# A change to a kernel

A Trainium2 kernel in Tile for eight cores. Each change is traced through the code before it is run; then its result is given, and at the end why.

## The reference

~~~python
import numpy as np
import jax
import jax.numpy as jnp
def _softmax(x, axis=-1):
    return jax.nn.softmax(x, axis=axis)
def _gelu(x):
    return jax.nn.gelu(x, approximate=True)
def _silu(x):
    return jax.nn.silu(x)
def _sigmoid(x):
    return jax.nn.sigmoid(x)
def _layernorm(x, axis=-1, eps=1e-05):
    m = jnp.mean(x, axis=axis, keepdims=True)
    v = jnp.var(x, axis=axis, keepdims=True)
    return (x - m) / jnp.sqrt(v + eps)
def _scatter_add(tgt, idx, src, axis=0):
    return tgt.at[idx].add(src)
def _segment_sum(src, seg, n):
    return jax.ops.segment_sum(src, seg, n)
kernel_name = 'mk_adj_resnorm_d1_adj_r2_d3861d'
def setup_float32(seed: int=0):
    np.random.seed(seed)
    _w = jnp.asarray
    def _rec_inputs():
        import jax
        import jax.numpy as jnp
        _gk = jax.random.key(0)
        x = 7.22e-05 + 1 * jax.random.normal(jax.random.fold_in(_gk, 1), (32, 256, 128), jnp.float32)
        _w = (1.0 + jnp.arange(256, dtype=jnp.float32)) ** (-0.5)
        _w = _w / _w.mean()
        _pij = jnp.clip(0.015625 * _w[:, None] * _w[None, :], 0.0, 1.0)
        _a = jax.random.uniform(jax.random.fold_in(_gk, 2), (32, 256, 256)) < _pij
        _a = jnp.logical_or(_a, jnp.swapaxes(_a, -1, -2))
        _a = jnp.logical_or(_a, jnp.eye(256, dtype=bool))
        _af = _a.astype(jnp.float32)
        adj = _af
        return (x, adj)
    x, adj = _rec_inputs()
    def _L0_gnn_setup():
        import jax, jax.numpy as jnp
        import numpy as np
        from jax import lax
        DIM = 128
        EPS = 1e-05
        def _bn(h, g, b, m, v):
            scale = g / jnp.sqrt(v + EPS)
            return h * scale[None, :, None] + (b - m * scale)[None, :, None]
        def _conv1d(h, w, pad):
            return lax.conv_general_dilated(h, w, window_strides=(1,), padding=[(pad, pad)], dimension_numbers=('NCH', 'OIH', 'NCH'))
        key = jax.random.key(0)
        ks = jax.random.split(key, 16)
        bs, n, d = (16, 1024, DIM)
        s = 0.05
        return {'x': jax.random.normal(ks[0], (bs, n, d), jnp.float32), 'mask': jnp.ones((bs, n, n), jnp.float32), 'w_se': jax.random.normal(ks[1], (3, d), jnp.float32) * s, 'b_se': jnp.zeros((3,), jnp.float32), 'conv1_w': jax.random.normal(ks[2], (d, d, 1), jnp.float32) * s, 'bn1_g': jnp.ones((d,), jnp.float32), 'bn1_b': jnp.zeros((d,), jnp.float32), 'bn1_m': jnp.zeros((d,), jnp.float32), 'bn1_v': jnp.ones((d,), jnp.float32), 'conv2_w': jax.random.normal(ks[3], (d, d, 17), jnp.float32) * s, 'bn2_g': jnp.ones((d,), jnp.float32), 'bn2_b': jnp.zeros((d,), jnp.float32), 'bn2_m': jnp.zeros((d,), jnp.float32), 'bn2_v': jnp.ones((d,), jnp.float32), 'w_msg': jax.random.normal(ks[4], (d, d), jnp.float32) * s, 'b_msg': jnp.zeros((d,), jnp.float32), 'w_ih': jax.random.normal(ks[5], (3 * d, 2 * d), jnp.float32) * s, 'b_ih': jnp.zeros((3 * d,), jnp.float32), 'w_hh': jax.random.normal(ks[6], (3 * d, d), jnp.float32) * s, 'b_hh': jnp.zeros((3 * d,), jnp.float32)}
    _L0_gnn_all = _L0_gnn_setup()
    _L0_gnn_in = {k: v for k, v in _L0_gnn_all.items() if k in ('w_se', 'b_se', 'conv1_w', 'bn1_g', 'bn1_b', 'bn1_m', 'bn1_v', 'conv2_w', 'bn2_g', 'bn2_b', 'bn2_m', 'bn2_v', 'w_msg', 'b_msg', 'w_ih', 'b_ih', 'w_hh', 'b_hh')}
    del _L0_gnn_all
    return {'x': x, 'adj': adj, 'L0_gnn_w_se': _L0_gnn_in['w_se'], 'L0_gnn_b_se': _L0_gnn_in['b_se'], 'L0_gnn_conv1_w': _L0_gnn_in['conv1_w'], 'L0_gnn_bn1_g': _L0_gnn_in['bn1_g'], 'L0_gnn_bn1_b': _L0_gnn_in['bn1_b'], 'L0_gnn_bn1_m': _L0_gnn_in['bn1_m'], 'L0_gnn_bn1_v': _L0_gnn_in['bn1_v'], 'L0_gnn_conv2_w': _L0_gnn_in['conv2_w'], 'L0_gnn_bn2_g': _L0_gnn_in['bn2_g'], 'L0_gnn_bn2_b': _L0_gnn_in['bn2_b'], 'L0_gnn_bn2_m': _L0_gnn_in['bn2_m'], 'L0_gnn_bn2_v': _L0_gnn_in['bn2_v'], 'L0_gnn_w_msg': _L0_gnn_in['w_msg'], 'L0_gnn_b_msg': _L0_gnn_in['b_msg'], 'L0_gnn_w_ih': _L0_gnn_in['w_ih'], 'L0_gnn_b_ih': _L0_gnn_in['b_ih'], 'L0_gnn_w_hh': _L0_gnn_in['w_hh'], 'L0_gnn_b_hh': _L0_gnn_in['b_hh']}
def reference_float32(x, adj, L0_gnn_w_se, L0_gnn_b_se, L0_gnn_conv1_w, L0_gnn_bn1_g, L0_gnn_bn1_b, L0_gnn_bn1_m, L0_gnn_bn1_v, L0_gnn_conv2_w, L0_gnn_bn2_g, L0_gnn_bn2_b, L0_gnn_bn2_m, L0_gnn_bn2_v, L0_gnn_w_msg, L0_gnn_b_msg, L0_gnn_w_ih, L0_gnn_b_ih, L0_gnn_w_hh, L0_gnn_b_hh):
    import jax
    import jax.numpy as jnp
    def _L0_gnn_ref(x, mask, w_se, b_se, conv1_w, bn1_g, bn1_b, bn1_m, bn1_v, conv2_w, bn2_g, bn2_b, bn2_m, bn2_v, w_msg, b_msg, w_ih, b_ih, w_hh, b_hh):
        import jax, jax.numpy as jnp
        import numpy as np
        from jax import lax
        DIM = 128
        EPS = 1e-05
        def _bn(h, g, b, m, v):
            scale = g / jnp.sqrt(v + EPS)
            return h * scale[None, :, None] + (b - m * scale)[None, :, None]
        def _conv1d(h, w, pad):
            return lax.conv_general_dilated(h, w, window_strides=(1,), padding=[(pad, pad)], dimension_numbers=('NCH', 'OIH', 'NCH'))
        d = x.shape[-1]
        xc = jnp.transpose(x, (0, 2, 1))
        h = _bn(_conv1d(xc, conv1_w, 0), bn1_g, bn1_b, bn1_m, bn1_v)
        h = jax.nn.relu(h)
        h = _bn(_conv1d(h, conv2_w, 8), bn2_g, bn2_b, bn2_m, bn2_v)
        x_conv = jnp.transpose(jax.nn.relu(h + xc), (0, 2, 1))
        s = x @ w_se.T + b_se
        sq = jnp.sum(s * s, axis=-1)
        dist = sq[:, :, None] + sq[:, None, :] - 2.0 * jnp.einsum('bnd,bmd->bnm', s, s)
        A = jnp.exp(-dist) * mask
        msg = jax.nn.relu(x @ w_msg.T + b_msg)
        x_nmp = jnp.einsum('bnm,bmd->bnd', A, msg)
        x_in = jnp.concatenate([x_conv, x_nmp], axis=-1)
        gi = x_in @ w_ih.T + b_ih
        gh = x @ w_hh.T + b_hh
        gi_r, gi_z, gi_n = (gi[..., :d], gi[..., d:2 * d], gi[..., 2 * d:])
        gh_r, gh_z, gh_n = (gh[..., :d], gh[..., d:2 * d], gh[..., 2 * d:])
        r = jax.nn.sigmoid(gi_r + gh_r)
        z = jax.nn.sigmoid(gi_z + gh_z)
        nn_ = jnp.tanh(gi_n + r * gh_n)
        return (1.0 - z) * nn_ + z * x
    x = _layernorm(x + _L0_gnn_ref(x, adj, L0_gnn_w_se, L0_gnn_b_se, L0_gnn_conv1_w, L0_gnn_bn1_g, L0_gnn_bn1_b, L0_gnn_bn1_m, L0_gnn_bn1_v, L0_gnn_conv2_w, L0_gnn_bn2_g, L0_gnn_bn2_b, L0_gnn_bn2_m, L0_gnn_bn2_v, L0_gnn_w_msg, L0_gnn_b_msg, L0_gnn_w_ih, L0_gnn_b_ih, L0_gnn_w_hh, L0_gnn_b_hh), axis=-1)
    return x
_drawn_inputs = setup_float32
def setup_float32(seed=0):
    import zlib
    import numpy as np
    out = dict(_drawn_inputs(seed))
    spreads = {'L0_gnn_b_se': (0.0, 2.0),
     'L0_gnn_bn1_g': (1.0, 0.6),
     'L0_gnn_bn1_b': (0.0, 0.462),
     'L0_gnn_bn1_m': (0.0, 0.418),
     'L0_gnn_bn1_v': (1.0, 0.6),
     'L0_gnn_bn2_g': (1.0, 0.6),
     'L0_gnn_bn2_b': (0.0, 0.7),
     'L0_gnn_bn2_m': (0.0, 0.644),
     'L0_gnn_bn2_v': (1.0, 0.6),
     'L0_gnn_b_msg': (0.0, 0.278),
     'L0_gnn_b_ih': (0.0, 0.295),
     'L0_gnn_b_hh': (0.0, 0.371)}
    factors = {}
    for name, (base, spread) in spreads.items():
        noise = np.random.default_rng([zlib.crc32(name.encode()), seed]).standard_normal(out[name].shape)
        drawn = base * np.exp(spread * noise) if base else spread * noise
        out[name] = jnp.asarray(drawn.astype(out[name].dtype))
    for name, factor in factors.items():
        out[name] = (out[name] * factor).astype(out[name].dtype)
    return out
def setup_inputs():
    return {k: jnp.asarray(v).astype(jnp.bfloat16) for k, v in setup_float32(0).items()}
def reference(**inputs):
    out = reference_float32(**{k: v.astype(jnp.float32) for k, v in inputs.items()})
    return jax.tree.map(lambda v: v.astype(jnp.bfloat16), out)
~~~

## The kernel

This version passes the check below.

~~~python
import concourse.bass as bass
import concourse.tile as tile
from concourse import mybir
from concourse.libnrt import PhysicalAddress, get_dma_mask_from_physical, logical_to_physical_core_id
from concourse.masks import make_identity
ACT = mybir.ActivationFunctionType
ALU = mybir.AluOpType
AX = mybir.AxisListType
BF = mybir.dt.bfloat16
F32 = mybir.dt.float32
I32 = mybir.dt.int32
NB, N, D, TAPS = 4, 256, 128, 17
T = NB * N
EPS = 1e-5
def input_shard_spec():
    eight = ("core_a", "core_b", "hbm")
    return {"x": (eight, None, None), "adj": (eight, None, None)}
def kernel(tc, ins, outs):
    nc = tc.nc
    I = {k.replace("L0_gnn_", ""): v for k, v in ins.items()}
    out = outs[0]
    ET = mybir.EngineType
    with (
        tc.sbuf_pool(name="sb", bufs=1) as P,
        tc.tile_pool(name="ps", bufs=1, space=bass.MemoryType.PSUM) as PS,
        nc.allow_non_contiguous_dma("bias columns"),
    ):
        y = P.tile([128, NB, 2, D], BF, name="y")
        gather = [P.tile([128, 8, 2 * D], BF, name=f"gather{b}") for b in range(NB)]
        with tc.manual_schedule(engines={ET.PE, ET.Activation, ET.DVE, ET.Pool, ET.SP}):
            nc.vector.memset(gather[3][:], 0.0)
            compute(tc, nc, I, P, PS, y, gather, out)
def compute(tc, nc, I, P, PS, y, gather, out):
    V = nc.vector
    col = lambda a: a.rearrange("(g p) -> p g", p=128)
    cb = P.tile([128, 16], BF, name="cb")
    xT = P.tile([128, T], BF, name="xT")
    nc.sync.dma_start_transpose(xT[:], I["x"].rearrange("b n d -> (b n) d"))
    wse3 = P.tile([128, 3], BF, name="wse3")
    nc.scalar.dma_start(out=wse3[:], in_=I["w_se"].rearrange("c d -> d c"))
    w2 = P.tile([128, D, TAPS], BF, name="w2")
    nc.scalar.dma_start(out=w2[:, 0:64, :], in_=I["conv2_w"][:, 0:64, :])
    nc.scalar.dma_start(out=cb[:, 6:7], in_=col(I["bn1_b"]))
    nc.scalar.dma_start(out=w2[:, 64:128, :], in_=I["conv2_w"][:, 64:128, :])
    ri = P.tile([128, 1], I32, name="ri")
    nc.gpsimd.iota(ri[:], [[0, 1]], base=0, channel_multiplier=1)
    nc.gpsimd.dma_start(out=cb[:, 0:1], in_=col(I["bn1_v"]))
    nc.gpsimd.dma_start(out=cb[:, 2:3], in_=col(I["bn1_g"]))
    nc.gpsimd.dma_start(out=cb[:, 4:5], in_=col(I["bn1_m"]))
    ident = P.tile([128, 128], BF, name="ident")
    make_identity(nc, ident[:])
    nc.gpsimd.dma_start(out=cb[:, 1:2], in_=col(I["bn2_v"]))
    w1T = P.tile([128, D], BF, name="w1T")
    nc.sync.dma_start_transpose(w1T[:], I["conv1_w"].rearrange("o i k -> o (i k)"))
    nc.sync.dma_start(out=cb[:, 5:6], in_=col(I["bn2_m"]))
    nc.sync.dma_start(out=cb[:, 7:8], in_=col(I["bn2_b"]))
    nc.sync.dma_start(out=cb[:, 3:4], in_=col(I["bn2_g"]))
    bmsg = P.tile([128, D], BF, name="bmsg")
    nc.sync.dma_start(out=bmsg[:], in_=I["b_msg"].rearrange("(r d) -> r d", r=1).broadcast_to([128, D]))
    wmT = P.tile([128, D], BF, name="wmT")
    nc.sync.dma_start_transpose(wmT[:], I["w_msg"][:, :])
    adjT = P.tile([128, 2, NB * N], BF, name="adjT")
    nc.sync.dma_start_transpose(adjT[:], I["adj"].rearrange("b n m -> (b n) m"))
    wa = P.tile([1, 1], F32, name="wa")
    nc.scalar.activation(wa[:], ident[0:1, 0:1], ACT.Exp)
    whT = P.tile([128, 3 * D], BF, name="whT")
    nc.sync.dma_start_transpose(whT[:], I["w_hh"][:, :])
    wiT = P.tile([128, 2, 3 * D], BF, name="wiT")
    nc.sync.dma_start_transpose(wiT[:], I["w_ih"][:, :])
    nc.sync.dma_start(out=cb[:, 8:11], in_=col(I["b_ih"]))
    nc.sync.dma_start(out=cb[:, 11:14], in_=col(I["b_hh"]))
    warm = P.tile([128, 512], BF, name="warm")
    V.memset(warm[:], -1.0)
    ones = P.tile([128, 128], BF, name="ones")
    nc.gpsimd.memset(ones[:], 1.0)
    mhalf = P.tile([128, 2], F32, name="mhalf")
    nc.gpsimd.memset(mhalf[:], -0.5)
    leps = P.tile([128, 1], F32, name="leps")
    nc.gpsimd.memset(leps[:], (EPS / D) ** 0.5)
    eps = P.tile([128, 1], F32, name="eps")
    nc.gpsimd.memset(eps[:], EPS)
    wp = PS.tile([128, 512], F32, name="wp", tag="c", bufs=2)
    def spin(n, cols=512):
        for _ in range(n):
            nc.tensor.matmul(wp[:, 0:cols], warm[:, 0:128], warm[:, 0:cols], start=True, stop=True)
    spin(6)
    rm = P.tile([128, 1], I32, name="rm")
    V.tensor_single_scalar(rm[:], ri[:], 31, op=ALU.bitwise_and)
    rf = P.tile([128, 1], F32, name="rf")
    V.tensor_copy(rf[:], rm[:])
    K = P.tile([128, 16], F32, name="K")
    kc = lambda i: K[:, i : i + 1]
    isS, g2, g5, g8, g11, neg, loN, cN, t1, cM, oneM, isS2 = [kc(i) for i in range(12)]
    V.tensor_single_scalar(isS, rf[:], 2.5, op=ALU.is_lt)
    V.tensor_single_scalar(g2, rf[:], 2.5, op=ALU.is_gt)
    V.tensor_single_scalar(g5, rf[:], 5.5, op=ALU.is_gt)
    V.tensor_single_scalar(g8, rf[:], 8.5, op=ALU.is_gt)
    V.tensor_single_scalar(g11, rf[:], 11.5, op=ALU.is_gt)
    V.tensor_scalar(neg, isS, 1.0, None, op0=ALU.subtract)
    V.tensor_sub(loN, g5, g8)
    V.tensor_sub(oneM, g2, g8)
    V.tensor_scalar(isS2, isS, 2.0, None, op0=ALU.mult)
    V.scalar_tensor_tensor(t1, g5, -1.0, loN, op0=ALU.mult, op1=ALU.subtract)
    V.tensor_scalar(cN, t1, 1.0, None, op0=ALU.add)
    V.scalar_tensor_tensor(t1, g11, -2.0, g8, op0=ALU.mult, op1=ALU.add)
    V.tensor_add(cM, t1, isS2)
    b1 = P.tile([128, 1], F32, name="b1")
    wS = P.tile([128, 11, 3], BF, name="wS")
    V.tensor_copy(wS[:], wse3[:].unsqueeze(1).broadcast_to([128, 11, 3]))
    wSf = wS[:].rearrange("p a c -> p (a c)")
    sp = PS.tile([128, N], F32, name="sp", tag="g", bufs=4)
    for b in range(NB):
        nc.tensor.matmul(sp[32 * b : 32 * b + 32, :], wSf[:, 0:32], xT[:, b * N : (b + 1) * N], start=True, stop=True)
    ve = P.tile([128, 2], F32, name="ve")
    rs = P.tile([128, 2], F32, name="rs")
    sc = P.tile([128, 2], F32, name="sc")
    bb = P.tile([128, 2], F32, name="bb")
    def bn_scale(i):
        k = slice(i, i + 1)
        nc.gpsimd.tensor_scalar(ve[:, k], cb[:, k], EPS, None, op0=ALU.add)
        nc.gpsimd.tensor_tensor(rs[:, k], ve[:, k], mhalf[:, k], op=ALU.pow)
        nc.gpsimd.tensor_mul(sc[:, k], cb[:, 2 + i : 3 + i], rs[:, k])
    bn_scale(0)
    nc.gpsimd.tensor_mul(b1[:], cb[:, 4:5], sc[:, 0:1])
    nc.gpsimd.tensor_sub(b1[:], cb[:, 6:7], b1[:])
    cen = P.tile([128, 128], BF, name="cen")
    V.tensor_scalar(cen[:], ident[:], -1.0 / D, None, op0=ALU.add)
    cen2 = P.tile([128, 128], BF, name="cen2")
    V.tensor_scalar(cen2[:], cen[:], 2.0, None, op0=ALU.mult)
    cenm = P.tile([128, 128], BF, name="cenm")
    V.tensor_scalar(cenm[:], cen[:], -1.0, None, op0=ALU.mult)
    h = P.tile([128, NB, 2, N // 2], BF, name="h")
    hp = []
    for i in range(2):
        p = PS.tile([128, 512], F32, name="p1", tag="g", bufs=4)
        nc.tensor.matmul(p[:], w1T[:], xT[:, i * 512 : (i + 1) * 512], start=True, stop=True)
        hp.append(p)
    def conv1_out(i):
        nc.scalar.activation(h[:, 2 * i : 2 * i + 2].rearrange("p b c j -> p b j c"), hp[i][:].rearrange("p (b j c) -> p b j c", b=2, c=2), ACT.Relu, bias=b1[:], scale=sc[:, 0:1])
    conv1_out(0)
    sb = P.tile([128, N], BF, name="sbf")
    V.tensor_copy(sb[:], sp[:])
    u = P.tile([128, N], BF, name="u")
    V.tensor_scalar(u[:], sb[:], neg, isS, op0=ALU.mult, op1=ALU.add)
    pq = P.tile([128, N], F32, name="pq")
    V.tensor_mul(pq[:], u[:], sb[:])
    fh = P.tile([128, N], BF, name="fh")
    tn = P.tile([128, N], F32, name="tn")
    tm = P.tile([128, N], F32, name="tm")
    V.tensor_copy(fh[:], pq[:])
    nc.gpsimd.tensor_scalar(tn[:], pq[:], loN, g8, op0=ALU.mult, op1=ALU.add)
    nc.gpsimd.tensor_scalar(tm[:], pq[:], g11, oneM, op0=ALU.mult, op1=ALU.add)
    bn_scale(1)
    nc.gpsimd.tensor_mul(bb[:, 1:2], cb[:, 5:6], sc[:, 1:2])
    nc.gpsimd.tensor_sub(bb[:, 1:2], cb[:, 7:8], bb[:, 1:2])
    gb = P.tile([128, 4], F32, name="gb")
    def gate_bias():
        nc.gpsimd.tensor_add(gb[:, 0:2], cb[:, 8:10], cb[:, 11:13])
        nc.gpsimd.tensor_scalar(gb[:, 1:2], gb[:, 1:2], -1.0, None, op0=ALU.mult)
        nc.gpsimd.tensor_copy(gb[:, 2:3], cb[:, 10:11])
        nc.gpsimd.tensor_copy(gb[:, 3:4], cb[:, 13:14])
    fn = P.tile([128, N], BF, name="fn")
    fm = P.tile([128, N], BF, name="fm")
    spin(1)
    w2T = P.tile([128, TAPS, D], BF, name="w2T")
    wP = P.tile([128, 9, D], BF, name="wP")
    wQ = P.tile([128, 9, D], BF, name="wQ")
    hs = P.tile([128, NB, N // 2], BF, name="hs")
    taps = list(range(0, TAPS, 2)) + list(range(1, TAPS, 2))
    for g, (k0, kn) in enumerate(((0, 3), (3, 3), (6, 3), (9, 4), (13, 4))):
        p = PS.tile([128, 4, D], BF, name="pw", **(dict(tag="t", bufs=2) if g < 2 else dict(tag="g", bufs=4)))
        for k in range(k0, k0 + kn):
            nc.tensor.transpose(p[:, k - k0, :], w2[:, :, taps[k]], ident[:])
        if g == 0:
            V.tensor_copy(w2T[:, k0 : k0 + kn, :], p[:, 0:kn, :])
            V.tensor_add(hs[:, 0:2], h[:, 0:2, 0, :], h[:, 0:2, 1, :])
        elif g == 2:
            V.tensor_copy(w2T[:, k0 : k0 + kn, :], p[:, 0:kn, :])
        else:
            nc.scalar.copy(w2T[:, k0 : k0 + kn, :], p[:, 0:kn, :])
    conv1_out(1)
    V.scalar_tensor_tensor(fn[:], fh[:], cN, tn[:], op0=ALU.mult, op1=ALU.add)
    V.scalar_tensor_tensor(fm[:], fh[:], cM, tm[:], op0=ALU.mult, op1=ALU.add)
    V.tensor_sub(wP[:, 0:4, :], w2T[:, 9:13, :], w2T[:, 0:4, :])
    V.tensor_sub(wP[:, 4:8, :], w2T[:, 13:17, :], w2T[:, 4:8, :])
    V.tensor_scalar(wP[:, 8, :], w2T[:, 8, :], -1.0, None, op0=ALU.mult)
    V.tensor_sub(wQ[:, 1:9, :], w2T[:, 9:17, :], w2T[:, 1:9, :])
    V.tensor_scalar(wQ[:, 0, :], w2T[:, 0, :], -1.0, None, op0=ALU.mult)
    xc = P.tile([128, T], BF, name="xc")
    conv_p = {}
    H = N // 2
    def conv2(b0, nb, part, between=None, at=1):
        bs = slice(b0, b0 + nb)
        if part == "T":
            conv_p[b0] = [PS.tile([128, nb, H], F32, name="pT", tag="c", bufs=2)]
        elif b0 == 3 or part == "P":
            pc = PS.tile([128, 2 if b0 < 3 else 1, nb, H], F32, name="p" + part, tag="c", bufs=2)
            conv_p[b0] += [pc[:, 0]] if b0 == 3 else [pc[:, 0], pc[:, 1], pc]
        if part == "T":
            dst, w, src = conv_p[b0][0][:], w2T, hs[:, bs, :]
        else:
            c = "PQ".index(part)
            dst, w, src = conv_p[b0][1 + c], (wP, wQ)[c], h[:, bs, 1 - c, :]
        for m in range(-4, 5):
            if m == at and between:
                between()
            lo, hi = max(0, -m), min(H, H - m)
            nc.tensor.matmul(dst[:, :, lo:hi], w[:, m + 4, :], src[:, :, lo + m : hi + m], start=(m == -4 and (b0 == 3 or part != "Q")), stop=(m == 4), skip_group_check=True)
    tx = {}
    def conv_t(b0, nb):
        t = P.tile([128, nb, H], F32, name="tsb", bufs=2)
        nc.scalar.activation(t[:], conv_p[b0][0][:], ACT.Identity, bias=bb[:, 1:2], scale=sc[:, 1:2])
        tx[b0] = P.tile([128, 2, nb, H], F32, name="tx", bufs=2)
        xv = xT[:, b0 * N : (b0 + nb) * N].rearrange("p (b j c) -> p c b j", b=nb, c=2)
        nc.gpsimd.tensor_add(tx[b0][:], xv, t[:].unsqueeze(1).broadcast_to([128, 2, nb, H]))
    def conv_out(b0, nb):
        xo = xc[:, b0 * N : (b0 + nb) * N].rearrange("p (b j c) -> p c b j", b=nb, c=2)
        a = P.tile([128, 2, nb, H], F32 if nb == 2 else BF, name=f"ca{nb}", bufs=2)
        V.scalar_tensor_tensor(a[:], conv_p[b0][3][:], sc[:, 1:2], tx[b0][:], op0=ALU.mult, op1=ALU.add)
        if nb == 2:
            nc.scalar.activation(xo, a[:], ACT.Relu)
        else:
            V.tensor_relu(xo, a[:])
    half = {}
    def conv_half(b, c):
        a = half[b, c] = P.tile([128, H], BF, name="cah", bufs=2)
        V.scalar_tensor_tensor(a[:], conv_p[b][1 + c][:, 0, :], sc[:, 1:2], tx[b][:, c, 0, :], op0=ALU.mult, op1=ALU.add)
    def half_out(b, c):
        V.tensor_relu(xc[:, b * N + c : (b + 1) * N : 2], half[b, c][:])
    msg = P.tile([128, 8, D], BF, name="msg")
    pm = []
    def messages():
        for i in range(2):
            p = PS.tile([128, 4, D], F32, name="pm", tag="t", bufs=2)
            for c in range(4):
                k = 4 * i + c
                nc.tensor.matmul(p[:, c, :], xT[:, k * 128 : (k + 1) * 128], wmT[:], start=(c == 0), stop=False, skip_group_check=True)
            pm.append(p)
    def msg_bias(i):
        row = slice(64 * i, 64 * i + 1)
        nc.tensor.matmul(pm[i][:], ones[row, :], bmsg[row, :].unsqueeze(1).broadcast_to([1, 4, D]), start=False, stop=True, skip_group_check=True)
        if i == 0:
            nc.scalar.activation(msg[:, 0:4, :], pm[0][:], ACT.Relu)
        else:
            V.tensor_relu(msg[:, 4:8, :], pm[1][:])
    xn = P.tile([128, T], BF, name="xn")
    am = P.tile([128, NB, 2, N], BF, name="am")
    def dist():
        ps = []
        for b in range(NB):
            p = PS.tile([128, 2, N], F32, name="pd", tag="g", bufs=4)
            ps.append(p)
        msg_bias(0)
        msg_bias(1)
        for mc in range(2):
            for b in range(NB):
                nc.tensor.matmul(
                    ps[b][:, mc, :],
                    fm[32 * b : 32 * b + 15, mc * 128 : (mc + 1) * 128],
                    fn[32 * b : 32 * b + 15, :],
                    start=True, stop=True,
                )
        for b in range(NB):
            e = P.tile([128, 2, N], BF, name="e", bufs=4)
            nc.scalar.activation(e[:], ps[b][:], ACT.Exp)
            V.tensor_mul(am[:, b], e[:], adjT[:, :, b * N : (b + 1) * N])
    def nmp(h):
        q = PS.tile([128, 2, N], F32, name="pn", tag="t", bufs=2)
        for i in range(2):
            b = 2 * h + i
            for mc in range(2):
                nc.tensor.matmul(q[:, i, :], msg[:, 2 * b + mc, :], am[:, b, mc, :], start=(i == 0 and mc == 0), stop=(mc == 1), skip_group_check=True)
        V.tensor_copy(xn[:, h * 512 : (h + 1) * 512], q[:].rearrange("p a n -> p (a n)"))
    G = lambda g: slice(g * D, (g + 1) * D)
    def mm(p, w, r, start, stop):
        nc.tensor.matmul(p, w, r, start=start, stop=stop, skip_group_check=True)
    class Piece:
        def __init__(self, b, c=None):
            self.b, self.c, self.g = b, c, None
            self.n = N if c is None else N // 2
            self.ts = slice(b * N, (b + 1) * N) if c is None else slice(b * N + c, (b + 1) * N, 2)
    def x_r(o):
        o.A = PS.tile([128, 2, o.n], F32, name="pA", tag="g", bufs=4)
        o.B = PS.tile([128, 2, o.n], F32, name="pB", tag="g", bufs=4)
        mm(o.A[:, 0, :], whT[:, G(0)], xT[:, o.ts], True, False)
        mm(o.A[:, 1, :], whT[:, G(2)], xT[:, o.ts], False, True)
    def x_z(o):
        mm(o.B[:, 1, :], whT[:, G(1)], xT[:, o.ts], True, False)
    def n_r(o):
        mm(o.A[:, 0, :], wiT[:, 1, G(0)], xn[:, o.ts], False, False)
    def n_z(o):
        mm(o.B[:, 1, :], wiT[:, 1, G(1)], xn[:, o.ts], False, False)
    def n_n(o):
        mm(o.B[:, 0, :], wiT[:, 1, G(2)], xn[:, o.ts], False, False)
    def post_r(o):
        mm(o.A[:, 0, :], wiT[:, 0, G(0)], xc[:, o.ts], False, True)
    def post_z(o):
        mm(o.B[:, 1, :], wiT[:, 0, G(1)], xc[:, o.ts], False, True)
    def post_n(o):
        mm(o.B[:, 0, :], wiT[:, 0, G(2)], xc[:, o.ts], False, True)
    def gru_x(o):
        x_r(o)
        x_z(o)
    def gru_n(o):
        n_r(o)
        n_n(o)
        n_z(o)
    def gru_post(o):
        post_r(o)
        post_z(o)
        post_n(o)
    def gate_r(o):
        o.r = P.tile([128, o.n], BF, name="r", bufs=2)
        nc.scalar.activation(o.r[:], o.A[:, 0, :], ACT.Sigmoid, bias=gb[:, 0:1])
    def gate_z(o):
        o.z = P.tile([128, o.n], BF, name="omz", bufs=2)
        nc.scalar.activation(o.z[:], o.B[:, 1, :], ACT.Sigmoid, bias=gb[:, 1:2], scale=-1.0)
    def gate(o):
        gate_r(o)
        gate_z(o)
    def rest(o, pe=False):
        o.v = P.tile([128, o.n], BF if pe else F32, name="vb" if pe else "v", bufs=2)
        V.scalar_tensor_tensor(o.v[:], o.A[:, 1, :], gb[:, 3:4], o.r[:], op0=ALU.add, op1=ALU.mult)
        if not pe:
            V.tensor_add(o.v[:], o.B[:, 0, :], o.v[:])
            o.pre = o.v[:]
    def rest_pe(o):
        mm(o.B[:, 0, :], ident[:], o.v[:], False, True)
        o.pre = o.B[:, 0, :]
    def cand(o):
        o.m = P.tile([128, o.n], BF, name="n", bufs=2)
        nc.scalar.activation(o.m[:], o.pre, ACT.Tanh, bias=gb[:, 2:3])
    def early(o):
        o.w = P.tile([128, o.n], BF, name="w", bufs=2)
        V.tensor_mul(o.w[:], o.z[:], xT[:, o.ts])
    def late(o):
        o.t = P.tile([128, o.n], BF, name="tt", bufs=2)
        V.tensor_mul(o.t[:], o.z[:], o.m[:])
    def blend(o):
        bd(o)
        bt(o)
    def bd(o):
        o.d = P.tile([128, o.n], BF, name="d", bufs=2)
        V.tensor_sub(o.d[:], o.m[:], xT[:, o.ts])
    def bt(o):
        o.t = P.tile([128, o.n], BF, name="tt", bufs=2)
        V.tensor_mul(o.t[:], o.z[:], o.d[:])
    def ln_x(o):
        if o.b == 3:
            o.qs = [PS.tile([128, D], F32, name="py", tag="c", bufs=2)[:] for i in range(2)]
        else:
            o.q = PS.tile([128, 2, D], F32, name="py", tag="t", bufs=2)
            o.qs = [o.q[:, i, :] for i in range(2)]
        for i in range(2):
            nc.tensor.matmul(o.qs[i], xT[:, o.b * N + i : (o.b + 1) * N : 2], cen2[:], start=(o.b == 3 or i == 0), stop=False, skip_group_check=True)
    x2 = P.tile([128, 2 * N], BF, name="x2")
    def total(o):
        o.s = P.tile([128, o.n], BF, name="s", bufs=2)
        V.tensor_add(o.s[:], x2[:, o.ts], o.t[:])
    def ln_s(o):
        o.q = PS.tile([128, 2, D], F32, name="py", tag="t", bufs=2)
        for i in range(2):
            nc.tensor.matmul(o.q[:, i, :], o.s[:, i::2], cen[:], start=(i == 0), stop=True, skip_group_check=True)
    def ln_w(o):
        for i in range(2):
            nc.tensor.matmul(o.qs[i], o.w[:, i::2], cenm[:], start=False, stop=False, skip_group_check=True)
    def ln_t(o):
        for i in range(2):
            nc.tensor.matmul(o.qs[i], o.t[:, i::2], cen[:], start=False, stop=True, skip_group_check=True)
    def ln_sq(o, i):
        if i == 0:
            o.ss = P.tile([128, 2], F32, name="ss", bufs=2)
        j = P.tile([128, D], BF, name="junk", bufs=2)
        nc.scalar.activation(j[:], o.q[:, i, :], ACT.Square, bias=leps[:], scale=D**-0.5, accum_out=o.ss[:, i : i + 1])
    def ln_pow(o, i=slice(0, 2)):
        if o.g is None:
            o.g = P.tile([128, 2], F32, name="gl", bufs=2)
        nc.gpsimd.tensor_tensor(o.g[:, i], o.ss[:, i], mhalf[:, i], op=ALU.pow)
    def ln_var(o):
        o.st = P.tile([128, 2, 6], F32, name="st")
        o.mv = P.tile([128, 2, 2], F32, name="mv")
        for i in range(2):
            V.bn_stats(o.st[:, i, :], o.qs[i])
        for i in range(2):
            V.bn_aggr(o.mv[:, i, :], o.st[:, i, :])
        o.g = P.tile([128, 2], F32, name="sd")
        nc.scalar.activation(o.g[:], o.mv[:, :, 1], ACT.Sqrt, bias=eps[:])
    def ln_root(o):
        V.reciprocal(o.g[:], o.g[:])
        V.tensor_scalar(y[:, o.b, 0, :], o.qs[0], o.g[:, 0:1], None, op0=ALU.mult)
        nc.scalar.activation(y[:, o.b, 1, :], o.qs[1], ACT.Copy, scale=o.g[:, 1:2])
    def ln_stat(o):
        for i in range(2):
            ln_sq(o, i)
        ln_pow(o)
    def ln_out(o):
        V.tensor_mul(y[:, o.b], o.q[:], o.g[:].unsqueeze(2).broadcast_to([128, 2, D]))
    conv2(0, 2, "T")
    conv_t(0, 2)
    messages()
    dist()
    conv2(0, 2, "P")
    nc.gpsimd.tensor_add(hs[:, 2:4], h[:, 2:4, 0, :], h[:, 2:4, 1, :])
    conv2(0, 2, "Q")
    gate_bias()
    nc.gpsimd.tensor_scalar(x2[:], xT[:, 0 : 2 * N], 2.0, None, op0=ALU.mult)
    nc.scalar.activation(wa[:], warm[0:1, 0:1], ACT.Sigmoid)
    conv_out(0, 2)
    nmp(0)
    nmp(1)
    with tc.collective(replica_groups=[list(range(8))], shared_outs=[g[:] for g in gather], sems=NB + 1) as cc:
        out_v = out.rearrange("(r b) (p c) d -> b p r (c d)", r=8, c=2)
        def arms(*engines):
            for arm in tc.SwitchCoreId(engines):
                rank = arm.logical % 8
                phys = lambda r: logical_to_physical_core_id(arm.logical - rank + r, arm.node_id_4, trn_type="TRN2")
                masks = [get_dma_mask_from_physical(phys(r), phys(0)) for r in range(1, 8)]
                yield rank, PhysicalAddress.from_phys(phys(0), node_id=arm.node_id_4), masks
        def push(b):
            for rank, root, masks in arms(mybir.EngineType.Pool):
                if rank:
                    mask = masks[rank - 1]
                    cc.remote_dma(gather[b][:, rank, :] if not(b==3 and False) else gather[b][:, rank, 0:128], y[:, b].rearrange("p c d -> p (c d)") if not (b==3 and False) else y[:, b].rearrange("p c d -> p (c d)")[:,0:128], remote_sem=cc.sems[b], pid=root.pnc, routing_id=root.rid, dma_engine_mask=mask, local_sem=cc.sems[NB])
                    if b == NB - 1:
                        cc.wait_inc(cc.sems[NB], NB * bin(mask).count("1"), acquire_for_writing=[y[:]], block_collective=True)
                elif b == 0:
                    cc.wait_entry_barrier(synchronizes=[g[:] for g in gather])
        def own(b):
            for rank, root, masks in arms(mybir.EngineType.SP):
                if not rank:
                    nc.sync.dma_start(out=out_v[b, :, 0], in_=y[:, b].rearrange("p c d -> p (c d)"))
        def store(b):
            for rank, root, masks in arms(mybir.EngineType.Pool, mybir.EngineType.SP):
                if not rank:
                    cc.wait_inc(cc.sems[b], sum(bin(m).count("1") for m in masks), acquire=[gather[b][:]])
                    nc.sync.dma_start(out=out_v[b, :, 1:8], in_=gather[b][:, 1:8, :])
        o0, o1, o2, o3 = (Piece(b) for b in range(NB))
        gru_x(o0)
        gru_x(o1)
        gru_n(o0)
        gru_post(o0)
        gru_n(o1)
        gru_post(o1)
        gate(o0)
        rest(o0)
        gate(o1)
        rest(o1)
        conv2(2, 1, "T")
        conv_t(2, 1)
        conv2(2, 1, "P")
        conv2(2, 1, "Q")
        cand(o0)
        cand(o1)
        gru_x(o2)
        conv2(3, 1, "T")
        conv_t(3, 1)
        blend(o0)
        conv_out(2, 1)
        bd(o1)
        total(o0)
        bt(o1)
        gru_n(o2)
        post_r(o2)
        post_z(o2)
        gate(o2)
        total(o1)
        rest(o2, True)
        conv2(3, 1, "P", lambda: ln_s(o0))
        ln_stat(o0)
        conv2(3, 1, "Q", lambda: ln_s(o1), -2)
        post_n(o2)
        rest_pe(o2)
        ln_stat(o1)
        cand(o2)
        conv_half(3, 0)
        early(o2)
        conv_half(3, 1)
        half_out(3, 0)
        half_out(3, 1)
        x_r(o3)
        n_r(o3)
        x_z(o3)
        n_z(o3)
        ln_out(o0)
        own(0)
        push(0)
        late(o2)
        post_r(o3)
        gate_r(o3)
        n_n(o3)
        post_n(o3)
        post_z(o3)
        gate_z(o3)
        ln_x(o2)
        ln_w(o2)
        ln_t(o2)
        rest(o3, True)
        rest_pe(o3)
        ln_sq(o2, 0)
        ln_pow(o2, slice(0, 1))
        ln_sq(o2, 1)
        cand(o3)
        ln_out(o1)
        own(1)
        push(1)
        ln_pow(o2, slice(1, 2))
        store(0)
        nc.scalar.activation(wa[:], eps[0:1, :], ACT.Sqrt)
        early(o3)
        late(o3)
        ln_x(o3)
        ln_w(o3)
        ln_t(o3)
        ln_out(o2)
        push(2)
        own(2)
        store(1)
        ln_var(o3)
        ln_root(o3)
        push(3)
        store(2)
        own(3)
        store(3)
~~~

## The check

Each version is built for the chip and then run in the instruction-level simulator with its race detector on. The run must end, and the outputs must be finite and agree with the reference within bounds. A version can fail by a data race, a semaphore race, a deadlock, NaN or inf, wrong values, a read of memory that it has not written, or a refusal by the build. The simulator fills memory that was never written with NaN and refuses most reads of bytes that still belong to an earlier tile. Tile gives a tile its slot at its first write; tiles of one tag take their slots in the order in which the code first writes them, while other ready work may be reordered; a deadlock over slots is found when the kernel is built.

## Change 1, to the kernel above

~~~diff
--- before.py
+++ after.py
@@ -28,7 +28,6 @@
         y = P.tile([128, NB, 2, D], BF, name="y")
         gather = [P.tile([128, 8, 2 * D], BF, name=f"gather{b}") for b in range(NB)]
         with tc.manual_schedule(engines={ET.PE, ET.Activation, ET.DVE, ET.Pool, ET.SP}):
-            nc.vector.memset(gather[3][:], 0.0)
             compute(tc, nc, I, P, PS, y, gather, out)
 def compute(tc, nc, I, P, PS, y, gather, out):
     V = nc.vector
@@ -408,7 +407,7 @@
     conv_out(0, 2)
     nmp(0)
     nmp(1)
-    with tc.collective(replica_groups=[list(range(8))], shared_outs=[g[:] for g in gather], sems=NB + 1) as cc:
+    with tc.collective(replica_groups=[list(range(8))], shared_outs=[g[:] for g in gather], sems=2 * NB + 1) as cc:
         out_v = out.rearrange("(r b) (p c) d -> b p r (c d)", r=8, c=2)
         def arms(*engines):
             for arm in tc.SwitchCoreId(engines):
@@ -420,20 +419,21 @@
             for rank, root, masks in arms(mybir.EngineType.Pool):
                 if rank:
                     mask = masks[rank - 1]
-                    cc.remote_dma(gather[b][:, rank, :] if not(b==3 and False) else gather[b][:, rank, 0:128], y[:, b].rearrange("p c d -> p (c d)") if not (b==3 and False) else y[:, b].rearrange("p c d -> p (c d)")[:,0:128], remote_sem=cc.sems[b], pid=root.pnc, routing_id=root.rid, dma_engine_mask=mask, local_sem=cc.sems[NB])
+                    cc.remote_dma(gather[b][:, rank, :], y[:, b].rearrange("p c d -> p (c d)"), remote_sem=cc.sems[2 * b + rank // 4], pid=root.pnc, routing_id=root.rid, dma_engine_mask=mask, local_sem=cc.sems[2 * NB])
                     if b == NB - 1:
-                        cc.wait_inc(cc.sems[NB], NB * bin(mask).count("1"), acquire_for_writing=[y[:]], block_collective=True)
+                        cc.wait_inc(cc.sems[2 * NB], NB * bin(mask).count("1"), acquire_for_writing=[y[:]], block_collective=True)
                 elif b == 0:
                     cc.wait_entry_barrier(synchronizes=[g[:] for g in gather])
         def own(b):
             for rank, root, masks in arms(mybir.EngineType.SP):
                 if not rank:
                     nc.sync.dma_start(out=out_v[b, :, 0], in_=y[:, b].rearrange("p c d -> p (c d)"))
-        def store(b):
+        def store(b, g):
+            rs = slice(1, 4) if g == 0 else slice(4, 8)
             for rank, root, masks in arms(mybir.EngineType.Pool, mybir.EngineType.SP):
                 if not rank:
-                    cc.wait_inc(cc.sems[b], sum(bin(m).count("1") for m in masks), acquire=[gather[b][:]])
-                    nc.sync.dma_start(out=out_v[b, :, 1:8], in_=gather[b][:, 1:8, :])
+                    cc.wait_inc(cc.sems[2 * b + g], sum(bin(m).count("1") for m in masks[rs.start - 1 : rs.stop - 1]), acquire=[gather[b][:, rs, :]])
+                    nc.sync.dma_start(out=out_v[b, :, rs], in_=gather[b][:, rs, :])
         o0, o1, o2, o3 = (Piece(b) for b in range(NB))
         gru_x(o0)
         gru_x(o1)
@@ -504,7 +504,8 @@
         own(1)
         push(1)
         ln_pow(o2, slice(1, 2))
-        store(0)
+        store(0, 0)
+        store(0, 1)
         nc.scalar.activation(wa[:], eps[0:1, :], ACT.Sqrt)
         early(o3)
         late(o3)
@@ -514,10 +515,13 @@
         ln_out(o2)
         push(2)
         own(2)
-        store(1)
+        store(1, 0)
+        store(1, 1)
         ln_var(o3)
         ln_root(o3)
         push(3)
-        store(2)
+        store(2, 0)
+        store(2, 1)
         own(3)
-        store(3)
+        store(3, 0)
+        store(3, 1)
~~~

### Trace

1. The hunks, in the order of the diff.
   - (a) Removes `nc.vector.memset(gather[3][:], 0.0)`. It touches buffer `gather[3]` and the DVE queue.
   - (b) Raises the collective's count from `sems=NB + 1` (5) to `sems=2 * NB + 1` (9).
   - (c) `push`: drops the two conditional operands, moves the remote semaphore to `cc.sems[2 * b + rank // 4]`, and moves the local semaphore to `cc.sems[2 * NB]`. The last wait follows it.
   - (d) `store(b)` becomes `store(b, g)`, with `rs` as `1:4` or `4:8`. The wait count, the acquired region and the DMA are cut to that slice.
   - (e) The four calls become eight, each pair in the place of the old call. No PSUM bank, pool tag or tile shape changes.

2. Hunk (a): does anything read bytes that only the memset wrote? `gather[3]` is `[128, 8, 2*D]`, and the memset covered slots 0 to 7. The readers in the new code are `in_=gather[b][:, rs, :]` with `rs` 1:4 and 4:8, so slots 1 to 7. Slot 0 is never read, because rank 0's rows go through `own(b)` straight from `y[:, b]`. Slots 1 to 7 are written by `remote_dma(gather[b][:, rank, :], ...)` for ranks 1 to 7, with full 256-element rows. Nothing that is read depends on the zeros.

3. Still hunk (a): a tile gets its slot at its first write, so does `gather[3]` now lack one? `gather[0]`, `gather[1]` and `gather[2]` have no local write in the earlier text either. Their first accesses are `shared_outs=[g[:] for g in gather]` and `remote_dma`. `gather[3]` now has the same sequence of accesses, in the same list and under its own name `gather3`. How the collective gives `shared_outs` an address is not printed. The printed fact is that three sibling tiles with the same shape and the same uses take this path. The four names are distinct, so none waits for another's slot. The removed memset carried no wait that another line names; `wait_entry_barrier(synchronizes=[g[:] for g in gather])` still covers all four tiles.

4. Hunk (b): the highest index used is `2 * NB` = 8, and nine semaphores give indices 0 to 8. The remote indices are 2b + 0 and 2b + 1 for b = 0..3, hence 0..7. Index 8 is only the local one, so there is no alias. Four more are small beside the 256 on the core, of which some are reserved.

5. Hunk (c), operands. The old conditionals were `not(b==3 and False)`, which is always true, so the selected operands were `gather[b][:, rank, :]` and the full `y[:, b]` row. The new line has exactly those. The source is `[128, 256]` and the destination is `[128, 256]`, both bf16.

6. Hunks (c) and (d), counts. `masks` is built for r in 1..7, so `masks[i]` belongs to rank i + 1, and the sender uses `masks[rank - 1]`.
   - First trip, b = 0, g = 0: senders with `rank // 4 == 0` and nonzero rank are 1, 2, 3. They increment sem 0. The wait sums `masks[0:3]`, ranks 1, 2, 3.
   - b = 0, g = 1: senders 4, 5, 6, 7 give 1 and increment sem 1. The wait sums `masks[3:7]`, ranks 4 to 7.
   - Middle, b = 2: sems 4 and 5, with the same two sums.
   - Last, b = 3: sems 6 and 7.

   Each old sum over seven masks is divided into three plus four without overlap, and the unit, one per engine in the mask, is kept. A wrong split would either hang or release early. Neither occurs.

7. Can a wait be met by an increment other than those it needs? Sem 2b + g is incremented only by batch b's pushes from that group, and each sender pushes once per b. The wait asks for the complete total. The DMA page of the Trainium skill warns that two in-flight DMAs on one semaphore can fill a partial count. Here several senders do share one semaphore, but the threshold is the sum of all of them, so it is reached only when every engine of every sender has reported. No smaller threshold is ever used.

8. The local semaphore. Each sender's four pushes add NB × popcount(mask) to sem 8. The wait at `b == NB - 1` is for `NB * bin(mask).count("1")` on that same index. This is again the full sum, so the `y` reads are all finished.

9. Hunk (d), regions. Suspicion: the store of slots 1:4 runs while ranks 4 to 7 may still write slots 4:8 of the same tile. In each partition, slots 1 to 3 are elements 256 to 1023, and slots 4 to 7 are elements 1024 to 2047. The bytes are disjoint. The acquire names exactly `gather[b][:, rs, :]`, the same slice that the DMA reads, so each read has its own wait in front of it. Slot 0 is now not acquired by any wait. Nobody writes it remotely (`if rank:`) and nobody reads it. Whether the collective's exit demands that all of a shared output be acquired is not printed.

10. The store DMA. `out_v[b, :, rs]` is `[128, 3, 256]` or `[128, 4, 256]`, and the source has the same shape. Together with `own`'s index 0 the rows 0, 1–3 and 4–7 cover all eight ranks once. An offset error would show as `4:8` missing rank 4 or 7; `rank // 4` is 1 for both, and both are inside. The source keeps partitions in dim 0, with later steps of 256 elements within the row.

11. Names. `rs` inside `store` shadows the outer tile `rs`. The assignment is local to `store`, while `bn_scale` reads the one in `compute`, which it was called with earlier. The parameter `g` is local too. The root's arm is a Python constant, so `masks[rs.start - 1 : rs.stop - 1]` is evaluated at build time.

12. Hunk (e), hang. On the root, the order is `push(1)`, `store(0, 0)`, `store(0, 1)`, then `push(2)`, `own(2)`, `store(1, 0)` and so on. A root wait on Pool or SP depends only on senders. Senders depend on the root only through the entry barrier, and the root's part in that comes ahead of all stores. Ranks 1 to 7 do nothing in `store`, so no sender waits for a root store. The root's later Pool work, `ln_pow(o2, slice(1, 2))`, precedes `store(0, 0)`; `o3` uses `ln_var`, which has no Pool instruction. A root Pool wait therefore delays no remote increment. Splitting one wait into two in series adds no edge back to a sender.

13. Weighing. The riskiest new access is `nc.sync.dma_start(out=out_v[b, :, rs], in_=gather[b][:, rs, :])` for the early half. The wait on `cc.sems[2 * b + g]` with the sum of exactly that group's masks, acquiring exactly that slice, closes it. The removed memset leaves no unwritten byte that is read. What remains open is the unseen treatment of the slot-0 region and of a shared output with no local write; three siblings show the latter. No failure was found, so the forecast is a pass.

Verdict before the run: it passes the check (chance of passing: 88 in 100).

### Result

The version passed the check.

## Why change 1 passed

A near version gave wrong values:

~~~text
AssertionError: relative error 2.500172e-01 > 2e-2
assert 0.250017215113817 < 0.02
~~~

From that version to this one (the hunks that bear on the fault; 3 others are left out):

~~~diff
--- before.py
+++ after.py
@@ -29,5 +29,4 @@
         gather = [P.tile([128, 8, 2 * D], BF, name=f"gather{b}") for b in range(NB)]
         with tc.manual_schedule(engines={ET.PE, ET.Activation, ET.DVE, ET.Pool, ET.SP}):
-            nc.vector.memset(gather[3][:], 0.0)
             compute(tc, nc, I, P, PS, y, gather, out)
 def compute(tc, nc, I, P, PS, y, gather, out):
@@ -421,7 +420,7 @@
                 if rank:
                     mask = masks[rank - 1]
-                    cc.remote_dma(gather[b][:, rank, :] if not(b==3 and rank>=4) else gather[b][:, rank, 0:128], y[:, b].rearrange("p c d -> p (c d)") if not (b==3 and rank>=4) else y[:, b].rearrange("p c d -> p (c d)")[:,0:128], remote_sem=cc.sems[b], pid=root.pnc, routing_id=root.rid, dma_engine_mask=mask, local_sem=cc.sems[NB])
+                    cc.remote_dma(gather[b][:, rank, :], y[:, b].rearrange("p c d -> p (c d)"), remote_sem=cc.sems[2 * b + rank // 4], pid=root.pnc, routing_id=root.rid, dma_engine_mask=mask, local_sem=cc.sems[2 * NB])
                     if b == NB - 1:
-                        cc.wait_inc(cc.sems[NB], NB * bin(mask).count("1"), acquire_for_writing=[y[:]], block_collective=True)
+                        cc.wait_inc(cc.sems[2 * NB], NB * bin(mask).count("1"), acquire_for_writing=[y[:]], block_collective=True)
                 elif b == 0:
                     cc.wait_entry_barrier(synchronizes=[g[:] for g in gather])
@@ -430,9 +429,10 @@
                 if not rank:
                     nc.sync.dma_start(out=out_v[b, :, 0], in_=y[:, b].rearrange("p c d -> p (c d)"))
-        def store(b):
+        def store(b, g):
+            rs = slice(1, 4) if g == 0 else slice(4, 8)
             for rank, root, masks in arms(mybir.EngineType.Pool, mybir.EngineType.SP):
                 if not rank:
-                    cc.wait_inc(cc.sems[b], sum(bin(m).count("1") for m in masks), acquire=[gather[b][:]])
-                    nc.sync.dma_start(out=out_v[b, :, 1:8], in_=gather[b][:, 1:8, :])
+                    cc.wait_inc(cc.sems[2 * b + g], sum(bin(m).count("1") for m in masks[rs.start - 1 : rs.stop - 1]), acquire=[gather[b][:, rs, :]])
+                    nc.sync.dma_start(out=out_v[b, :, rs], in_=gather[b][:, rs, :])
         o0, o1, o2, o3 = (Piece(b) for b in range(NB))
         gru_x(o0)
~~~

The place most likely to break is the split of one count into two. Sender and reader must divide the ranks alike: `remote_sem=cc.sems[2 * b + rank // 4]` puts ranks 1 to 3 on the even semaphore and 4 to 7 on the odd one. `masks[rs.start - 1 : rs.stop - 1]` sums entries 0 to 2, then 3 to 6, and `acquire=[gather[b][:, rs, :]]` makes the store's read wait for that count. In `store`, `cc.wait_inc` only declares the coming count and executes nothing; this core's later reads and writes of the acquired slice wait for that count, and here the only such access is the store's read.

The other condition is that every byte stored has been sent. The near version failed it: for `b==3 and rank>=4` it sent `gather[b][:, rank, 0:128]`. The store still read 256 elements, and the last 128 held zeros from `nc.vector.memset(gather[3][:], 0.0)`, so the result stayed finite. That is 4/8 of the ranks, 1/4 of the batches and half a row: 1/16 of the output. If the error is a norm ratio, its size is likely the square root, 0.25, against the message's 0.250017. The full-row `cc.remote_dma(gather[b][:, rank, :], ...)` prevents this and makes the memset needless. A short send without the memset is not run.

On a chip. No chip run of this version is shown, and a pass in the simulator leaves that open.

The trace in hindsight. Steps 2, 5 and 6 decided it: full rows are sent, and the counts split three plus four. Step 12 is false where it supposes a Pool wait, in "A root wait on Pool or SP depends only on senders" and "A root Pool wait therefore delays no remote increment": the stores' `cc.wait_inc` calls execute nothing and hold no engine themselves, so there is no such Pool wait; each gates later reads and writes of its acquired slice, here the store's DMA, whose wait is on SP. Its conclusion of no hang stands. The pass settles for this check the doubts of steps 3 and 9: `gather[3]` needs no local write, and leaving slot 0 unacquired is accepted. Step 3 rested on unseen builder treatment, inferred from three siblings.

To carry over. When a gather's semaphore is split by sender group, check that the sender's index, the mask sum and the acquired slice name the same ranks. When the buffer's memset goes too, check that each send covers every byte the store reads.
